# Expert FFN down projection: high and low weight halves taken in one wide matmul, with a two-step evacuation on the vector engine

A Trainium2 kernel in raw Bass, reviewed for correctness before it was run.

## The reference

~~~python
import numpy as np
import jax
import jax.numpy as jnp
def _softmax(x, axis=-1):
    return jax.nn.softmax(x, axis=axis)
def _gelu(x):
    return jax.nn.gelu(x, approximate=True)
def _silu(x):
    return jax.nn.silu(x)
def _sigmoid(x):
    return jax.nn.sigmoid(x)
def _layernorm(x, axis=-1, eps=1e-05):
    m = jnp.mean(x, axis=axis, keepdims=True)
    v = jnp.var(x, axis=axis, keepdims=True)
    return (x - m) / jnp.sqrt(v + eps)
def _scatter_add(tgt, idx, src, axis=0):
    return tgt.at[idx].add(src)
def _segment_sum(src, seg, n):
    return jax.ops.segment_sum(src, seg, n)
kernel_name = 'mk_xattn_ffn_d1_seqx_r8_5c8827'
def setup_inputs(seed: int=0):
    np.random.seed(seed)
    _w = jnp.asarray
    def _rec_inputs():
        import jax
        import jax.numpy as jnp
        _rk = jax.random.key(seed)
        x = -0.0003929 + 0.9999 * jax.random.normal(jax.random.fold_in(_rk, 1), (1, 1024, 128), jnp.float32)
        _lenS = 1024 - jax.random.randint(jax.random.fold_in(_rk, 7), (1,), 0, max(1, 1024 // 4) + 1, jnp.int32)
        _lenS2 = 6404 - jax.random.randint(jax.random.fold_in(_rk, 8), (1,), 0, max(1, 6404 // 4) + 1, jnp.int32)
        _ctx_1024P = jax.random.normal(jax.random.fold_in(_rk, 11), (1, 16, 128), jnp.float32)
        _ctx_1024c = jax.random.dirichlet(jax.random.fold_in(_rk, 511), 0.3 * jnp.ones((16,), jnp.float32), (1, 6404))
        _ctx_1024t = jnp.einsum('bsk,bkd->bsd', _ctx_1024c, _ctx_1024P)
        _ctx_1024t = _ctx_1024t * jax.lax.rsqrt(jnp.mean(jnp.square(_ctx_1024t)) + 1e-12) * 0.953939
        ctx_1024 = -1.39393e-06 + 0.999914 * (_ctx_1024t + 0.3 * jax.random.normal(jax.random.fold_in(_rk, 611), (1, 6404, 128), jnp.float32))
        return (x, ctx_1024)
    x, ctx_1024 = _rec_inputs()
    def _L0_xattn_setup():
        import jax, jax.numpy as jnp
        import numpy as np
        B, C_LEN, Q_LEN, D = (8, 256, 64, 128)
        key = jax.random.key(seed)
        ks = jax.random.split(key, 10)
        scale = 1.0 / np.sqrt(D)
        return {'c': jax.random.normal(ks[0], (B, C_LEN, D), dtype=jnp.float32), 'q': jax.random.normal(ks[1], (B, Q_LEN, D), dtype=jnp.float32), 'w_cq': jax.random.normal(ks[2], (D,), dtype=jnp.float32) * scale, 'b_cq': jax.random.normal(ks[3], (), dtype=jnp.float32) * scale, 'w_c': jax.random.normal(ks[4], (D,), dtype=jnp.float32) * scale, 'b_c': jax.random.normal(ks[5], (), dtype=jnp.float32) * scale, 'w_q': jax.random.normal(ks[6], (D,), dtype=jnp.float32) * scale, 'b_q': jax.random.normal(ks[7], (), dtype=jnp.float32) * scale, 'W_l': jax.random.normal(ks[8], (D, 4 * D), dtype=jnp.float32) * (1.0 / np.sqrt(4 * D)), 'b_l': jax.random.normal(ks[9], (D,), dtype=jnp.float32) * (1.0 / np.sqrt(4 * D))}
    _L0_xattn_all = _L0_xattn_setup()
    _L0_xattn_in = {k: v for k, v in _L0_xattn_all.items() if k in ('w_cq', 'b_cq', 'w_c', 'b_c', 'w_q', 'b_q', 'W_l', 'b_l')}
    del _L0_xattn_all
    def _L0_ffn_setup():
        import jax, jax.numpy as jnp
        import numpy as np
        B, S, H, F, E = (4, 256, 128, 512, 8)
        key = jax.random.key(seed)
        ks = jax.random.split(key, 8)
        s = 1.0 / np.sqrt(H)
        sf = 1.0 / np.sqrt(F)
        return {'x': jax.random.normal(ks[0], (B, S, H), jnp.float32), 'wr': jax.random.uniform(ks[1], (H, E), jnp.float32, -s, s), 'br': jax.random.uniform(ks[2], (E,), jnp.float32, -s, s), 'w1': jax.random.uniform(ks[3], (E, H, F), jnp.float32, -s, s), 'b1': jax.random.uniform(ks[4], (E, F), jnp.float32, -s, s), 'w2': jax.random.uniform(ks[5], (E, F, H), jnp.float32, -sf, sf), 'b2': jax.random.uniform(ks[6], (E, H), jnp.float32, -sf, sf)}
    _L0_ffn_all = _L0_ffn_setup()
    _L0_ffn_in = {k: v for k, v in _L0_ffn_all.items() if k in ('wr', 'br', 'w1', 'b1', 'w2', 'b2')}
    del _L0_ffn_all
    return {'x': x, 'ctx_1024': ctx_1024, 'L0_xattn_w_cq': _L0_xattn_in['w_cq'], 'L0_xattn_b_cq': _L0_xattn_in['b_cq'], 'L0_xattn_w_c': _L0_xattn_in['w_c'], 'L0_xattn_b_c': _L0_xattn_in['b_c'], 'L0_xattn_w_q': _L0_xattn_in['w_q'], 'L0_xattn_b_q': _L0_xattn_in['b_q'], 'L0_xattn_W_l': _L0_xattn_in['W_l'], 'L0_xattn_b_l': _L0_xattn_in['b_l'], 'L0_ffn_wr': _L0_ffn_in['wr'], 'L0_ffn_br': _L0_ffn_in['br'], 'L0_ffn_w1': _L0_ffn_in['w1'], 'L0_ffn_b1': _L0_ffn_in['b1'], 'L0_ffn_w2': _L0_ffn_in['w2'], 'L0_ffn_b2': _L0_ffn_in['b2']}
def reference(x, ctx_1024, L0_xattn_w_cq, L0_xattn_b_cq, L0_xattn_w_c, L0_xattn_b_c, L0_xattn_w_q, L0_xattn_b_q, L0_xattn_W_l, L0_xattn_b_l, L0_ffn_wr, L0_ffn_br, L0_ffn_w1, L0_ffn_b1, L0_ffn_w2, L0_ffn_b2):
    import jax
    import jax.numpy as jnp
    def _L0_xattn_ref(c, q, w_cq, b_cq, w_c, b_c, w_q, b_q, W_l, b_l):
        import jax, jax.numpy as jnp
        import numpy as np
        B, C_LEN, Q_LEN, D = (8, 256, 64, 128)
        cq = jnp.einsum('bcd,bqd,d->bcq', c, q, w_cq) + b_cq
        s = (c @ w_c + b_c)[:, :, None] + (q @ w_q + b_q)[:, None, :] + cq
        a = jax.nn.softmax(s, axis=2)
        c2q_att = jnp.einsum('bcq,bqd->bcd', a, q)
        b_att = jax.nn.softmax(jnp.max(s, axis=2), axis=1)
        q2c_att = jnp.einsum('bc,bcd->bd', b_att, c)[:, None, :]
        x = jnp.concatenate([c, c2q_att, c * c2q_att, c * q2c_att], axis=-1)
        z = x @ W_l.T + b_l
        return z
    def _L0_ffn_ref(x, wr, br, w1, b1, w2, b2):
        import jax, jax.numpy as jnp
        import numpy as np
        B, S, H, F, E = (4, 256, 128, 512, 8)
        scores = jnp.einsum('bsh,he->bse', x, wr) + br
        expert_id = jnp.argmax(scores, axis=-1)
        h = jnp.einsum('bsh,ehf->ebsf', x, w1) + b1[:, None, None, :]
        h = jax.nn.gelu(h, approximate=False)
        y = jnp.einsum('ebsf,efh->ebsh', h, w2) + b2[:, None, None, :]
        one_hot = jax.nn.one_hot(expert_id, E, dtype=x.dtype)
        out = jnp.einsum('ebsh,bse->bsh', y, one_hot)
        return out
    x = x + _L0_xattn_ref(_layernorm(x, axis=-1), ctx_1024, L0_xattn_w_cq, L0_xattn_b_cq, L0_xattn_w_c, L0_xattn_b_c, L0_xattn_w_q, L0_xattn_b_q, L0_xattn_W_l, L0_xattn_b_l)
    x = x + _L0_ffn_ref(_layernorm(x, axis=-1), L0_ffn_wr, L0_ffn_br, L0_ffn_w1, L0_ffn_b1, L0_ffn_w2, L0_ffn_b2)
    return x
_drawn_inputs = setup_inputs
def setup_inputs(seed=0):
    import zlib
    import numpy as np
    out = dict(_drawn_inputs(seed))
    spreads = {}
    factors = {'L0_ffn_b1': 3.742}
    for name, (base, spread) in spreads.items():
        noise = np.random.default_rng([zlib.crc32(name.encode()), seed]).standard_normal(out[name].shape)
        drawn = base * np.exp(spread * noise) if base else spread * noise
        out[name] = jnp.asarray(drawn.astype(out[name].dtype))
    for name, factor in factors.items():
        out[name] = (out[name] * factor).astype(out[name].dtype)
    return out
~~~

## The kernel before

This version passed the check below.

Parts that the change does not touch are left out, as marked.

~~~python
import concourse.bass as bass
from concourse import mybir
from contextlib import ExitStack
import math
F32 = mybir.dt.float32
F16 = mybir.dt.float16
I32 = mybir.dt.int32
ACT = mybir.ActivationFunctionType
ALU = mybir.AluOpType
AX = mybir.AxisListType
P = 128
def build(nc, x, ctxT, ctx, w3, b3, wlT, b_l, wr, br, w1, b1, w2, b2, out):
    N, D = x.shape
    Q = ctx.shape[0]
    E, _, F = w1.shape
    T = N // P
    QT = -(-Q // P)
    QF = Q // P
    QTAIL = Q - QF * P
    QP = QT * P
    FC = F // P
    CH = 512
    NCH = -(-Q // CH)
    GR = 2 * CH
    NG = -(-Q // GR)
    TW = GR // P
    TAILP = QP - (NG - 1) * GR
    GS = 16.0
    LIFT = 14 * math.log(2.0)
    EPS = 1e-5
    WC = E * F // (T // 2)
    NB = T + E - 1
    ROUTE_CONSTS = 17
    NSMALL, NLATE = 2, 4
    ROW = 2 * D + 1
    NOWHERE = 1 << 20
    RING = 3
    BATCHES = ((0, 3), (3, 7), (7, 11), (11, NB))
    XRE = E * F + (F + D) + (F + D) // 2
    LAG = 4
# ... lines 41 to 45 left out
    with es:
        def sb(name, shape, dt=F32):
            return es.enter_context(nc.sbuf_tensor(name, shape, dt))
        def sem(name):
            return es.enter_context(nc.semaphore(name))
# ... lines 51 to 55 left out
        w1p = sb("w1p", [P, 2, E * F], F16)
        w2p = sb("w2p", [P, 2, E * F], F16)
        qTh = sb("qTh", [P, Q], F16)
        qTl = sb("qTl", [P, Q], F16)
        qn = sb("qn", [P, QT, 2, D], F16)
        S = sb("S", [P, Q])
# ... lines 62 to 64 left out
        PT = sb("PT", [P, 2 * QT, P], F16)
# ... lines 66 to 100 left out
        stageN = PT[:, :, :].rearrange("p j c -> p (j c)").bitcast(F32)
        x_re = stageT[:, XRE:XRE + N].rearrange("p (t d) -> p t d", d=D)
        b12 = stageT[:, XRE + N:XRE + N + (F + D) // 2].bitcast(F16)
        pick = stageT[:, E * F:E * F + E * P // 2].bitcast(F16).rearrange("p (e w) -> p e w", w=P)
        empty = stageT[:, E * F + E * P // 2:E * F + E * P // 2 + ROW]
        before = sb("before", [P, P], F16)
        ones16 = sb("ones16", [P, P], F16)
        iota_e = sb("iota_e", [P, E])
        ints = sb("ints", [P, NB * E], I32)
        kedge = sb("kedge", [P, E, T])
        slot_no = sb("slot_no", [P, NB, E])
        tri = sb("tri", [P, E, E])
        token = sb("token", [P, T], I32)
        aT, caT = qTh[:, 0:2 * N].bitcast(F32), qTh[:, 2 * N:4 * N].bitcast(F32)
        pay = qTl[:, 0:2 * T * ROW].bitcast(F32).rearrange("p (t w) -> p t w", w=ROW)
        at = [0]
        def carve(n, dt=F32):
            at[0] += n
            return S[:, at[0] - n:at[0]].bitcast(dt) if dt != F32 else S[:, at[0] - n:at[0]]
        rows = carve(NB * ROW).rearrange("p (b w) -> p b w", w=ROW)
        hf = carve(RING * F).rearrange("p (r f) -> p r f", f=F)
        more = carve(E * T).rearrange("p (a b) -> p a b", b=T)
        rank = carve(T * E).rearrange("p (a b) -> p a b", b=E)
        rsc = carve(T * E).rearrange("p (a b) -> p a b", b=E)
        cand = carve(T * E).rearrange("p (a b) -> p a b", b=E)
        past = carve(NB * E).rearrange("p (a b) -> p a b", b=E)
        oneh = carve(T * E // 2, F16).rearrange("p (a b) -> p a b", b=E)
        nblk, sblk, eblk = carve(E), carve(E), carve(E)
        posf, rmx, bexpf = carve(T), carve(T), carve(NB)
        pos, bexp = carve(T, I32), carve(NB, I32)
        parts_ring = Phl[:, :, :, :].rearrange("p r a w -> p (r a w)")
        hp = parts_ring[:, 0:RING * 2 * F].rearrange("p (r a f) -> p r a f", r=RING, a=2)
        x2n = pay[:, :, 0:D]
        x1 = pay[:, :, D:2 * D]
        x2T = Pf[:, 0, 0:N]
        xTp = Pf[:, 1:3, :].rearrange("p r w -> p (r w)")[:, 0:NB * P].bitcast(F16)\
            .rearrange("p (a b w) -> p a b w", a=2, w=P)
        yf = stageT[:, 0:NB * D].rearrange("p (b d) -> p b d", d=D)
        x_sb = Pf[:, 0, :].rearrange("p (t d) -> p t d", d=D)
        b12f = stageT[0:40, E * F:E * F + F + D]
        b12t = stageT[0:40, E * F + F + D:E * F + F + D + (F + D) // 2].bitcast(F16)
        psS = [es.enter_context(nc.psum_tensor(f"psS{i}", [P, GR], F32)) for i in range(3)]
        psX = es.enter_context(nc.psum_tensor("psX", [P, CH], F32))
        psO = es.enter_context(nc.psum_tensor("psO", [P, CH], F32))
        psA = [psO, psX]
        x_landed = sem("x_landed")
        x_re_landed = sem("x_re_landed")
        x_re_ready = sem("x_re_ready")
        small_landed = sem("small_landed")
        qT_landed = [sem(f"qT_landed{n}") for n in range(NG)]
        qn_landed = [sem(f"qn_landed{n}") for n in range(NG)]
        qtail_landed = sem("qtail_landed")
        late_landed = sem("late_landed")
        w_landed = [sem(f"w_landed{k}") for k in range(T)]
        consts_ready = sem("consts_ready")
        tail_zeroed = sem("tail_zeroed")
        var_ready = sem("var_ready")
        sqrt_ready = sem("sqrt_ready")
        c_ready = sem("c_ready")
        cT_in_psum = sem("cT_in_psum")
        g_ready = sem("g_ready")
        vecs16_ready = sem("vecs16_ready")
        cT_ready = sem("cT_ready")
        late_g_ready = sem("late_g_ready")
        late_gh_ready = sem("late_gh_ready")
        late_gl_ready = sem("late_gl_ready")
        qTh_ready = sem("qTh_ready")
        qTl_ready = sem("qTl_ready")
        qTl_pool_ready = sem("qTl_pool_ready")
        qnh_ready = sem("qnh_ready")
        qn_ready = sem("qn_ready")
        scores_in_psum = sem("scores_in_psum")
# ... lines 173 to 190 left out
        eb_ready = sem("eb_ready")
        q2c_in_psum = sem("q2c_in_psum")
        wc2_ready = sem("wc2_ready")
        aT_in_psum = sem("aT_in_psum")
        caT_ready = sem("caT_ready")
        z_in_psum = sem("z_in_psum")
        x2n_ready = sem("x2n_ready")
        x2T_in_psum = sem("x2T_in_psum")
        x2T_ready = sem("x2T_ready")
        router_in_psum = sem("router_in_psum")
        chosen_ready = sem("chosen_ready")
        ranks_in_psum = sem("ranks_in_psum")
        dve_chain = sem("dve_chain")
        route_consts = sem("route_consts")
        w_high = sem("w_high")
        w_low = sem("w_low")
        b12_landed = sem("b12_landed")
        b12_ready = sem("b12_ready")
        empty_ready = sem("empty_ready")
        slots_emptied = sem("slots_emptied")
        tokens_ready = sem("tokens_ready")
        experts_ready = sem("experts_ready")
        pos_ready = sem("pos_ready")
        rows_sent = sem("rows_sent")
        rows_landed = [sem(f"rows_landed{g}") for g in range(len(BATCHES))]
        xT_in_psum = sem("xT_in_psum")
        xT_high = sem("xT_high")
        xT_low = sem("xT_low")
        h_in_psum = sem("h_in_psum")
        h_high = sem("h_high")
        h_full = sem("h_full")
        h_low = sem("h_low")
        y_in_psum = sem("y_in_psum")
        y_ready = sem("y_ready")
        y_landed = sem("y_landed")
        xs = nc.dram_tensor("rows_by_expert", [NB * P, ROW], F32).ap()
        block = es.enter_context(nc.Block())
        psH = [psS[i][:, 0:CH] for i in range(RING)]
        psY = [psS[i][:, CH:CH + D] for i in range(RING)]
        psXT = [psX, psO]
        H = T // 2
        GROUPS = ((0, H), (H, T - 1), (T - 1, T))
        TURNS = ((0, H), (H, T - 2), (T - 2, T - 1), (T - 1, T))
        aT_psum = [psS[2][:, 0:CH], psS[2][:, CH:GR], psS[2][:, CH:GR], psO[:, 0:P]]
        z_psum = [psS[0][:, 0:CH], psS[1][:, 0:CH], psO[:, P:P + D]]
        x2T_psum = [psS[2][:, 0:CH], psS[2][:, CH:GR]]
        cT_psum = [psO, psX]
        router_psum = psS[0][:, CH:CH + T * E]
        rank_psum, count_psum = psS[0][:, 0:T * E], psS[1][:, 0:E]
        POOL_LOW = (0, 2, 5)
        DVE_LOW = [n for n in range(NG) if n not in POOL_LOW]
        def ctx_rows(n):
            j0, j1 = n * 8, min(n * 8 + 8, QT)
            return stageN[:, j0 * D:j1 * D].rearrange("p (j d) -> p j d", d=D), j0, j1
        LOW_POOL = (3,)
        LOW_DVE = [e for e in range(NG) if e not in LOW_POOL]
        def wait_low(eng, t, e):
            if isinstance(t, int) and t == T - 1:
                eng.wait_ge(low_done, t * len(LOW_DVE) + e + 1)
            elif e in LOW_POOL:
                eng.wait_ge(low_pool_done, t * len(LOW_POOL) + LOW_POOL.index(e) + 1)
            else:
                eng.wait_ge(low_done, t * len(LOW_DVE) + LOW_DVE.index(e) + 1)
        def piece(e):
            n, w = len(tiles(e)), cols(e, GR)[1] - e * GR
            buf = Phl[:, e % 3, :, :] if e < NG - 1 else Ptail[:, :, :]
            return (buf.rearrange("p a w -> p (a w)"), buf[:, 0, 0:w], buf[:, 1, 0:w],
                    PT[:, 2 * e * TW:2 * e * TW + 2 * n, :])
        @block.sync
        def _(sp):
            sp.dma_start(x_sb[:, :, :], x.rearrange("(t p) d -> p t d", p=P)).then_inc(x_landed, 16)
            for n in range(NG):
                a, b = cols(n, GR)
                sp.dma_start(stageT[:, a:b], ctxT[:, a:b]).then_inc(qT_landed[n], 16)
            for n in range(NG):
                j0, j1 = n * 8, min(n * 8 + 8, QF)
# ... lines 267 to 276 left out
            def load_w1(k):
                n = E // H
                sp.dma_start(stageT[:, k * WC:(k + 1) * WC].rearrange("p (e f) -> p e f", f=F),
                             w1[k * n:(k + 1) * n].rearrange("e h f -> h e f")).then_inc(w_landed[k], 16)
            def load_w2(k):
                n = E // H
                sp.wait_ge(w_low, k + 1)
                sp.dma_start(stageT[:, k * WC:(k + 1) * WC].rearrange("p (e k d) -> p e k d", k=FC, d=D),
                             w2[k * n:(k + 1) * n].rearrange("e (k p) d -> p e k d", p=P)).then_inc(w_landed[H + k], 16)
            sp.dma_start(x_re, x.rearrange("(t p) d -> p t d", p=P)).then_inc(x_re_landed, 16)
# ... lines 287 to 299 left out
            for t in range(T):
                for e in range(NG):
# ... lines 302 to 304 left out
                    elif e == 2 and t < 2 + H:
                        load_w2(t - 2)
                if 1 <= t <= NB // RING:
                    sp.wait_ge(empty_ready, 2)
                    sp.dma_start(xs[(t - 1) * RING * P:t * RING * P, :].rearrange("(k p) w -> p k w", p=P),
                                 empty[:, :].unsqueeze(1).broadcast_to([P, RING, ROW])).then_inc(slots_emptied, 16)
            sp.wait_ge(rows_sent, 16 * T)
            for g, (s0, s1) in enumerate(BATCHES):
# ... lines 313 to 315 left out
        def _(pool):
# ... lines 317 to 333 left out
            pool.wait_ge(late_gh_ready, 1)
            nc.gpsimd.tensor_tensor(gl[:, CH:N], g32[:, CH:N], gh[:, CH:N], ALU.subtract).then_inc(late_gl_ready, 1)
            step = [0]
            def then(ins):
# ... lines 338 to 386 left out
            nc.gpsimd.tensor_tensor(x_re, x_re, blr[:, :].unsqueeze(1).broadcast_to([P, T, D]),
                                    ALU.add).then_inc(x_re_ready, 1)
            split(0)
            for t in range(2, T - 1):
# ... lines 391 to 397 left out
            pool.wait_ge(tokens_ready, 1)
            pool.wait_ge(slots_emptied, 16 * (NB // RING))
            pool.wait_ge(pos_ready, 1)
            for t in range(T):
                pool.indirect_dma_start(out=xs, out_offset=bass.IndirectOffsetOnAxis(ap=pos[:, t:t + 1], axis=0),
                                        in_=pay[:, t, :], in_offset=None).then_inc(rows_sent, 16)
            for b in range(NB):
                pool.wait_ge(y_ready, b + 1)
                pool.indirect_dma_start(out=out, out_offset=bass.IndirectOffsetOnAxis(
                                            ap=rows[:, b, 2 * D:ROW].bitcast(I32), axis=0),
                                        in_=yf[:, b, :], in_offset=None, bounds_check=N - 1,
                                        oob_is_err=False).then_inc(y_landed, 16)
            pool.wait_ge(y_landed, 16 * NB)
        @block.scalar
        def _(act):
# ... lines 413 to 420 left out
            for n in range(NG):
# ... lines 422 to 424 left out
                act.wait_ge(qT_landed[n], 16)
                nc.scalar.copy(qTh[:, a:b], stageT[:, a:b]).then_inc(qTh_ready, 1)
            for n in range(NG):
                act.wait_ge(qn_landed[n], 16)
# ... lines 429 to 434 left out
            for h in range(2):
                nc.scalar.copy(cT[:, h * CH:(h + 1) * CH], cT_psum[h][:, :]).then_inc(cT_ready, 1)
            act.wait_ge(vecs16_ready, 1)
            nc.scalar.activation(g32[:, CH:N], cT_psum[1][:, :], ACT.Identity, bias=vecs16[:, 1:2],
                                 scale=vecs16[:, 0:1]).then_inc(late_g_ready, 1)
            act.wait_ge(late_g_ready, 1)
            nc.scalar.copy(gh[:, CH:N], g32[:, CH:N]).then_inc(late_gh_ready, 1)
            def exp_piece(t, e):
                a, b = cols(e, GR)
# ... lines 444 to 449 left out
                nc.scalar.activation(Pf[:, e % 3, 0:b - a], S[:, a:b], ACT.Exp, bias=negb[:, bass.ds(t, 1)],
                                     accum_out=Lp[:, bass.ds(t * NG + e, 1)]).then_inc(exp_done, 1)
            def high(t, e, has_prev):
                act.wait_ge(exp_done, t * NG + e + 1)
# ... lines 454 to 487 left out
            def hidden(b):
                i = b % RING
                act.wait_ge(h_in_psum, b + 1)
                if b >= RING:
                    act.wait_ge(y_in_psum, b - RING + 1)
                    act.wait_ge(h_low, b - RING + 1)
                nc.scalar.activation(hp[:, i, 0, :], psH[i], ACT.Gelu).then_inc(h_high, 1)
                nc.scalar.activation(hf[:, i, :], psH[i], ACT.Gelu).then_inc(h_full, 1)
            x_high(0)
# ... lines 497 to 502 left out
        def _(dve):
# ... lines 504 to 516 left out
            def normalise(src, dst, t0, t1, done):
                r = slice(t0, t1)
                nc.vector.tensor_scalar(sc2[:, r], mv[:, r, 1], EPS, None, ALU.add).then_inc(var_ready, 1)
                norms[0] += 1
                dve.wait_ge(sqrt_ready, norms[0])
# ... lines 522 to 539 left out
            link(nc.vector.tensor_copy(gh[:, 0:CH], g32[:, 0:CH]))
            nc.vector.tensor_tensor(gl[:, 0:CH], g32[:, 0:CH], gh[:, 0:CH], ALU.subtract).then_inc(g_ready, 1)
            statistics(x_sb, H, T)
            normalise(x_sb, c_sb, H, T, c_ready)
# ... lines 544 to 558 left out
            def row_max(u):
# ... lines 560 to 563 left out
                nc.vector.tensor_scalar(negb[:, bass.ds(u, 1)], mx[:, bass.ds(u, 1)], -1.0, LIFT,
                                        ALU.mult, ALU.add).then_inc(negb_ready, 1)
            def low(t, e):
                if e in LOW_POOL and not (isinstance(t, int) and t == T - 1):
# ... lines 568 to 571 left out
            def attended(t, odd):
                nc.vector.tensor_reduce(out=Ls[:, :], in_=Lp[:, bass.ds(t * NG, NG)], axis=AX.X,
                                        op=ALU.add).then_inc(o_small, 1)
                dve.wait_ge(o_small, 3 * t + 1)
                nc.vector.reciprocal(Li[:, :], Ls[:, :]).then_inc(o_small, 1)
# ... lines 577 to 580 left out
                nc.vector.scalar_tensor_tensor(out=a_sb[:, bass.ts(t, D)], in0=psA[odd][:, D:2 * D], scalar=Li[:, :],
                                               in1=otmp[:, :], op0=ALU.mult, op1=ALU.add).then_inc(o_out, 1)
            def step(t, odd, has_prev, has_next):
                for e in range(NG):
# ... lines 585 to 611 left out
            def residual(g):
# ... lines 613 to 616 left out
                link(nc.vector.tensor_tensor(x1[:, t0:t1, :],
                                             z_psum[g][:, 0:(t1 - t0) * D].rearrange("p (t d) -> p t d", d=D),
                                             x_re[:, t0:t1, :], ALU.add))
            def router_operand(h):
                dve.wait_ge(x2T_in_psum, h + 1)
                nc.vector.tensor_copy(x2T[:, h * H * P:(h + 1) * H * P], x2T_psum[h][:, :]).then_inc(x2T_ready, 1)
            dve.wait_ge(max_parts, T)
            dve.wait_ge(row_term_ready, 1)
            link(nc.vector.tensor_tensor(Mrow[:, :], mx[:, :], row_term[:, :], ALU.add))
            nc.vector.tensor_reduce(out=m1[:, :], in_=Mrow[:, :], axis=AX.X, op=ALU.max).then_inc(m1_ready, 1)
            low(T - 1, 0)
            dve.wait_ge(m1T_in_psum, 1)
            nc.vector.tensor_reduce(out=m2[:, :], in_=psS[1][0:1, 0:P], axis=AX.X, op=ALU.max).then_inc(m2_ready, 1)
            transposed(0)
            low(T - 1, 1)
            dve.wait_ge(top_in_psum, 1)
            nc.vector.tensor_scalar(nM[:, :], psS[0][:, CH:CH + 1], -1.0, None, ALU.mult).then_inc(nM_ready, 1)
            transposed(1)
            low(T - 1, 2)
# ... lines 636 to 638 left out
            dve.wait_ge(q2c_in_psum, 1)
            link(nc.vector.reciprocal(Bi[:, :], psS[1][:, CH:CH + 1]))
            link(nc.vector.tensor_tensor(q2c[:, :], psS[0][:, CH:CH + 1], Bi[:, :], ALU.mult))
            dve.wait_ge(late_landed, 16 * NLATE)
            nc.vector.scalar_tensor_tensor(out=wc2[:, :], in0=wl[:, 3, :], scalar=q2c[:, :], in1=wl[:, 0, :],
                                           op0=ALU.mult, op1=ALU.add).then_inc(wc2_ready, 1)
            low(T - 1, 5)
            transposed(2)
# ... lines 647 to 660 left out
            link(nc.vector.tensor_tensor(rsc[:, :, :], router_psum.rearrange("p (t e) -> p t e", e=E),
                                         brs[:, :].unsqueeze(1).broadcast_to([P, T, E]), ALU.add))
            link(nc.vector.tensor_reduce(out=rmx[:, :], in_=rsc[:, :, :], axis=AX.X, op=ALU.max))
            link(nc.vector.tensor_tensor(cand[:, :, :], rsc[:, :, :],
# ... lines 665 to 667 left out
            link(nc.vector.scalar_tensor_tensor(out=cand[:, :, :], in0=cand[:, :, :], scalar=float(E), in1=iob,
                                                op0=ALU.mult, op1=ALU.add))
            link(nc.vector.tensor_reduce(out=rmx[:, :], in_=cand[:, :, :], axis=AX.X, op=ALU.min))
            nc.vector.tensor_tensor(oneh[:, :, :], iob, rmx[:, :].unsqueeze(2).broadcast_to([P, T, E]),
                                    ALU.is_equal).then_inc(chosen_ready, 1)
            dve.wait_ge(ranks_in_psum, 1)
            link(nc.vector.tensor_tensor(more[:, :, :], count_psum.unsqueeze(2).broadcast_to([P, E, T]),
                                         kedge[:, :, :], ALU.is_gt))
            link(nc.vector.tensor_reduce(out=nblk[:, :], in_=more[:, :, :], axis=AX.X, op=ALU.add))
            link(nc.vector.tensor_tensor(more[:, :, :], tri[:, :, :],
                                         nblk[:, :].unsqueeze(1).broadcast_to([P, E, E]), ALU.mult))
            link(nc.vector.tensor_reduce(out=sblk[:, :], in_=more[:, :, :], axis=AX.X, op=ALU.add))
            link(nc.vector.tensor_tensor(rank[:, :, :], rank_psum.rearrange("p (t e) -> p t e", e=E),
                                         sblk[:, :].unsqueeze(1).broadcast_to([P, T, E]), ALU.add))
            link(nc.vector.tensor_tensor(rank[:, :, :], rank[:, :, :], oneh[:, :, :], ALU.mult))
            link(nc.vector.tensor_reduce(out=posf[:, :], in_=rank[:, :, :], axis=AX.X, op=ALU.add))
            nc.vector.tensor_copy(pos[:, :], posf[:, :]).then_inc(pos_ready, 1)
            link(nc.vector.scalar_tensor_tensor(out=eblk[:, :], in0=nblk[:, :], scalar=float(P), in1=sblk[:, :],
                                                op0=ALU.mult, op1=ALU.add))
            link(nc.vector.tensor_tensor(past[:, :, :], eblk[:, :].unsqueeze(1).broadcast_to([P, NB, E]),
                                         slot_no[:, :, :], ALU.is_le))
            link(nc.vector.tensor_reduce(out=bexpf[:, :], in_=past[:, :, :], axis=AX.X, op=ALU.add))
            nc.vector.tensor_scalar(bexp[:, :], bexpf[:, :], float(E - 1), None, ALU.min).then_inc(experts_ready, 1)
            def x_low(g):
                s0, s1 = BATCHES[g]
                dve.wait_ge(xT_high, g + 1)
                nc.vector.tensor_tensor(xTp[:, 1, s0:s1, :],
                                        psXT[g % 2][:, 0:(s1 - s0) * P].rearrange("p (b w) -> p b w", w=P),
                                        xTp[:, 0, s0:s1, :], ALU.subtract).then_inc(xT_low, 1)
            def hidden_low(b):
                i = b % RING
                dve.wait_ge(h_full, b + 1)
                nc.vector.tensor_tensor(hp[:, i, 1, :], hf[:, i, :], hp[:, i, 0, :], ALU.subtract).then_inc(h_low, 1)
            def finish(b):
                dve.wait_ge(y_in_psum, b + 1)
                nc.vector.tensor_tensor(yf[:, b, :], psY[b % RING], rows[:, b, D:2 * D], ALU.add).then_inc(y_ready, 1)
            x_low(0)
            for b in range(NB):
                for g, (s0, _) in enumerate(BATCHES):
                    if g and b == max(s0 - 3, 0):
                        x_low(g)
                hidden_low(b)
                if b >= 2:
                    finish(b - 2)
            finish(NB - 2)
            finish(NB - 1)
        @block.tensor
        def _(pe):
            pe.wait_ge(consts_ready, 3)
            def turn_c(h):
                for t in range(h * H, (h + 1) * H):
                    pe.wait_ge(c_ready, t + 1)
                    last = nc.tensor.transpose(cT_psum[h][:, (t - h * H) * P:(t - h * H + 1) * P], c_sb[:, t, :],
                                               idf[:, :])
                last.then_inc(cT_in_psum, 1)
            turn_c(0)
            def scores(u, c, has_prev):
                a, b = cols(c, CH)
                n = c // 2
                if c % 2 == 0:
                    if n >= 3:
                        pe.wait_ge(scores_out, u * NG + n - 2)
                    elif has_prev and n == 0:
                        pe.wait_ge(scores_out, u * NG)
                dst = psS[n % 3][:, (c % 2) * CH:(c % 2) * CH + b - a]
                g_h, g_l = gh[:, bass.ts(u, P)], gl[:, bass.ts(u, P)]
                nc.tensor.matmul(dst, g_h, qTh[:, a:b], start=True, stop=False)
                nc.tensor.matmul(dst, g_h, qTl[:, a:b], start=False, stop=False)
                last = nc.tensor.matmul(dst, g_l, qTh[:, a:b], start=False, stop=True)
                if c % 2 == 1 or c == NCH - 1:
                    last.then_inc(scores_in_psum, 1)
            def weighted(t, odd, e, has_prev):
                pe.wait_ge(pT_landed[e], 16 * (t + 1))
                if not has_prev:
                    pe.wait_ge(qn_ready, e + 1)
                if has_prev and e == 0 and (not isinstance(t, int) or t > 1):
                    pe.wait_ge(o_out, t - 1)
                n = len(tiles(e))
                for i, j in enumerate(tiles(e)):
                    nc.tensor.matmul(psA[odd][:, 0:2 * D], PT[:, 2 * e * TW + i, :],
                                     qn[:, j, :, :].rearrange("p a d -> p (a d)"),
                                     start=(j == 0), stop=False, skip_group_check=True)
                    last = nc.tensor.matmul(psA[odd][:, 0:D], PT[:, 2 * e * TW + n + i, :], qn[:, j, 0, :],
                                            start=False, stop=(j == QT - 1), skip_group_check=True)
                last.then_inc(pv_done, 1)
            def row_terms():
                pe.wait_ge(cT_ready, 2)
                pe.wait_ge(late_g_ready, 1)
                nc.tensor.matmul(psX[:, 0:T], ones[0:3, :], b3r[:, :], start=True, stop=False, skip_group_check=True)
                for t in range(T):
                    last = nc.tensor.matmul(psX[:, t:t + 1], cT[:, t * P:(t + 1) * P], vecs[:, 2:3],
                                            start=False, stop=(t == T - 1), skip_group_check=True)
                last.then_inc(row_term_in_psum, 1)
            def step(t, odd, has_prev, has_next):
                for e in range(NG):
# ... lines 763 to 772 left out
            for c in range(NCH):
                if c % 2 == 0 and c // 2 in DVE_LOW:
                    pe.wait_ge(qTl_ready, DVE_LOW.index(c // 2) + 1)
                elif c % 2 == 0:
                    pe.wait_ge(qTl_pool_ready, POOL_LOW.index(c // 2) + 1)
                scores(0, c, False)
                if c == 3:
                    turn_c(1)
            step(0, 0, False, True)
            pe.wait_ge(qn_ready, NG)
            pe.wait_ge(row_term_ready, 1)
# ... lines 784 to 787 left out
            def turn_a(g):
# ... lines 789 to 792 left out
                for t in range(t0, t1):
                    last = nc.tensor.transpose(aT_psum[g][:, (t - t0) * P:(t - t0 + 1) * P],
                                               a_sb[:, t * D:(t + 1) * D], idf[:, :])
                last.then_inc(aT_in_psum, 1)
            def linear_a(g):
                t0, t1 = TURNS[g]
# ... lines 799 to 809 left out
            def linear_c(g):
                t0, t1 = GROUPS[g]
                pe.wait_ge(wc2_ready, 1)
                for t in range(t0, t1):
                    last = nc.tensor.matmul(z_psum[g][:, (t - t0) * D:(t - t0 + 1) * D], cT[:, t * P:(t + 1) * P],
                                            wc2[:, :], start=False, stop=(t == t1 - 1), skip_group_check=True)
                last.then_inc(z_in_psum, 1)
            def turn_x2(h):
                pe.wait_ge(x2n_ready, (h + 1) * H)
                for t in range(h * H, (h + 1) * H):
                    last = nc.tensor.transpose(x2T_psum[h][:, (t - h * H) * P:(t - h * H + 1) * P], x2n[:, t, :],
                                               idf[:, :])
                last.then_inc(x2T_in_psum, 1)
            def router(h):
                pe.wait_ge(x2T_ready, h + 1)
                for t in range(h * H, (h + 1) * H):
                    last = nc.tensor.matmul(router_psum[:, t * E:(t + 1) * E], x2T[:, t * P:(t + 1) * P], wrs[:, :],
                                            start=True, stop=True)
                if h == 1:
                    last.then_inc(router_in_psum, 1)
            pe.wait_ge(scores_out, T * NG)
            turn_a(0)
            turn_a(1)
            pe.wait_ge(m1_ready, 1)
            nc.tensor.transpose(psS[1][0:1, 0:P], m1[:, :], idf[:, :]).then_inc(m1T_in_psum, 1)
            weighted(T - 2, 0, 3, True)
            pe.wait_ge(m2_ready, 1)
            nc.tensor.matmul(psS[0][:, CH:CH + 1], ones[0:1, :], m2[:, :], start=True, stop=True)\
                .then_inc(top_in_psum, 1)
            weighted(T - 2, 0, 4, True)
# ... lines 840 to 844 left out
            for t in range(T):
                nc.tensor.matmul(psS[0][:, CH:CH + 1], c_sb[:, t, :], eb[:, t:t + 1], start=(t == 0), stop=(t == T - 1))
            nc.tensor.matmul(psS[1][:, CH:CH + 1], ones[:, :], es1[:, :], start=True, stop=True)\
                .then_inc(q2c_in_psum, 1)
            weighted(T - 1, 1, 0, True)
# ... lines 850 to 865 left out
            pe.wait_ge(chosen_ready, 1)
            nc.tensor.matmul(rank_psum, before[:, :], oneh[:, :, :].rearrange("p t e -> p (t e)"),
                             start=True, stop=False, skip_group_check=True)
            for t in range(T - 1):
                nc.tensor.matmul(rank_psum[:, (t + 1) * E:T * E], ones16[:, :],
                                 oneh[:, t, :].unsqueeze(1).broadcast_to([P, T - 1 - t, E]),
                                 start=False, stop=(t == T - 2), skip_group_check=True)
            for t in range(T):
                last = nc.tensor.matmul(count_psum, ones16[:, :], oneh[:, t, :], start=(t == 0), stop=(t == T - 1))
            last.then_inc(ranks_in_psum, 1)
            def turn(g):
                s0, s1 = BATCHES[g]
                pe.wait_ge(rows_landed[g], 16)
                if g >= 2:
                    pe.wait_ge(xT_low, g - 1)
                for b in range(s0, s1):
                    last = nc.tensor.transpose(psXT[g % 2][:, (b - s0) * P:(b - s0 + 1) * P], rows[:, b, 0:D], idf[:, :])
                last.then_inc(xT_in_psum, 1)
            expert_reg = [pe.alloc_register(f"expert{j}") for j in range(NB)]
            def up(b):
                i, e = b % RING, ex[b]
                g = [s0 <= b < s1 for s0, s1 in BATCHES].index(True)
                pe.wait_ge(xT_low, g + 1)
                if b >= RING:
                    pe.wait_ge(h_full, b - RING + 1)
                for f in range(FC):
                    dst = psH[i][:, f * P:(f + 1) * P]
                    w_h, w_l = (w1p[:, a, bass.ds(e * F + f * P, P)] for a in range(2))
                    nc.tensor.matmul(dst, w_h, xTp[:, 0, b, :], start=True, stop=False)
                    nc.tensor.matmul(dst, w_h, xTp[:, 1, b, :], start=False, stop=False)
                    nc.tensor.matmul(dst, w_l, xTp[:, 0, b, :], start=False, stop=False)
                    last = nc.tensor.matmul(dst, b12[:, f * P:(f + 1) * P],
                                            pick[:, bass.ds(e, 1), :].rearrange("p o w -> p (o w)"),
                                            start=False, stop=True)
                last.then_inc(h_in_psum, 1)
            def down(b):
                i, e = b % RING, ex[b]
                if b >= RING:
                    pe.wait_ge(y_ready, b - RING + 1)
                nc.tensor.matmul(psY[i], pick[:, bass.ds(e, 1), :].rearrange("p o w -> p (o w)"),
                                 b12[:, F:F + D], start=True, stop=False, skip_group_check=True)
                pe.wait_ge(h_high, b + 1)
                for f in range(FC):
                    for a in range(2):
                        nc.tensor.matmul(psY[i], hp[:, i, 0, f * P:(f + 1) * P], w2p[:, a, bass.ds(e * F + f * P, P)],
                                         start=False, stop=False, skip_group_check=True)
                pe.wait_ge(h_low, b + 1)
                for f in range(FC):
                    last = nc.tensor.matmul(psY[i], hp[:, i, 1, f * P:(f + 1) * P],
                                            w2p[:, 0, bass.ds(e * F + f * P, P)],
                                            start=False, stop=(f == FC - 1), skip_group_check=True)
                last.then_inc(y_in_psum, 1)
            pe.wait_ge(b12_ready, 1)
            pe.wait_ge(route_consts, ROUTE_CONSTS)
            pe.wait_ge(w_low, T)
            pe.wait_ge(experts_ready, 1)
            pe.reg_load(expert_reg, bexp[0:1, :])
            ex = [pe.snap(r, min_val=0, max_val=E - 1) for r in expert_reg]
            turn(0)
            up(0)
            turn(1)
            up(1)
            for b in range(NB):
                for g, (s0, _) in enumerate(BATCHES):
                    if g >= 2 and b == s0 - 5:
                        turn(g)
                if b + 2 < NB:
                    up(b + 2)
                down(b)
def kernel(**inputs):
    import numpy as _np
    import concourse.bacc as _bacc
    from concourse import mybir as _mybir
    from concourse.bass_utils import run_bass_kernel_spmd as _run
    a = {k: _np.asarray(v) for k, v in inputs.items()}
    arrays = {
        "in_x": a["x"][0],
        "in_ctxT": a["ctx_1024"][0].T,
        "in_ctx": a["ctx_1024"][0],
        "in_w3": _np.stack([a["L0_xattn_w_cq"], a["L0_xattn_w_q"], a["L0_xattn_w_c"]], axis=1),
        "in_b3": _np.stack([a["L0_xattn_b_cq"], a["L0_xattn_b_c"], a["L0_xattn_b_q"]]),
        "in_wlT": a["L0_xattn_W_l"].T,
# ... lines 948 to 955 left out
    arrays = {k: _np.ascontiguousarray(v) for k, v in arrays.items()}
    nc = _bacc.Bacc("TRN2", target_bir_lowering=False, num_devices=1)
    args = [nc.dram_tensor(k, v.shape, _mybir.dt.from_np(v.dtype), kind="ExternalInput").ap()
            for k, v in arrays.items()]
    args.append(nc.dram_tensor("out_x", arrays["in_x"].shape, _mybir.dt.float32, kind="ExternalOutput").ap())
# ... lines 961 to 964 left out
~~~

## The change

For each block of 128 routed tokens, the down projection multiplies the high part of the hidden activations by both fp16 halves of the second weight matrix. The change does this in one 256-column matmul per 128-row chunk. The high-weight product goes to the first D columns of `psY` and the low-weight product to the next D, so each stationary operand is used once where it was used twice. The bias and the low-activation product are then added to the first half only. The vector engine adds the low-weight half to the residual in a small ring `yt` (`finish_half`), then adds the main half (`finish`), with the low-part subtraction for the next block placed between the two.

~~~diff
--- before.py
+++ after.py
@@ -135,8 +135,9 @@
         x2T = Pf[:, 0, 0:N]
         xTp = Pf[:, 1:3, :].rearrange("p r w -> p (r w)")[:, 0:NB * P].bitcast(F16)\
             .rearrange("p (a b w) -> p a b w", a=2, w=P)
         yf = stageT[:, 0:NB * D].rearrange("p (b d) -> p b d", d=D)
+        yt = stageT[:, NB * D:(NB + RING) * D].rearrange("p (r d) -> p r d", d=D)
         x_sb = Pf[:, 0, :].rearrange("p (t d) -> p t d", d=D)
         b12f = stageT[0:40, E * F:E * F + F + D]
         b12t = stageT[0:40, E * F + F + D:E * F + F + D + (F + D) // 2].bitcast(F16)
         psS = [es.enter_context(nc.psum_tensor(f"psS{i}", [P, GR], F32)) for i in range(3)]
@@ -220,14 +221,15 @@
         h_high = sem("h_high")
         h_full = sem("h_full")
         h_low = sem("h_low")
         y_in_psum = sem("y_in_psum")
+        y_part = sem("y_part")
         y_ready = sem("y_ready")
         y_landed = sem("y_landed")
         xs = nc.dram_tensor("rows_by_expert", [NB * P, ROW], F32).ap()
         block = es.enter_context(nc.Block())
         psH = [psS[i][:, 0:CH] for i in range(RING)]
-        psY = [psS[i][:, CH:CH + D] for i in range(RING)]
+        psY = [psS[i][:, CH:CH + 2 * D] for i in range(RING)]
         psXT = [psX, psO]
         H = T // 2
         GROUPS = ((0, H), (H, T - 1), (T - 1, T))
         TURNS = ((0, H), (H, T - 2), (T - 2, T - 1), (T - 1, T))
@@ -697,20 +699,28 @@
             def hidden_low(b):
                 i = b % RING
                 dve.wait_ge(h_full, b + 1)
                 nc.vector.tensor_tensor(hp[:, i, 1, :], hf[:, i, :], hp[:, i, 0, :], ALU.subtract).then_inc(h_low, 1)
+            def finish_half(b):
+                dve.wait_ge(y_in_psum, b + 1)
+                nc.vector.tensor_tensor(yt[:, b % RING, :], psY[b % RING][:, D:2 * D], rows[:, b, D:2 * D],
+                                        ALU.add).then_inc(y_part, 1)
             def finish(b):
                 dve.wait_ge(y_in_psum, b + 1)
-                nc.vector.tensor_tensor(yf[:, b, :], psY[b % RING], rows[:, b, D:2 * D], ALU.add).then_inc(y_ready, 1)
+                dve.wait_ge(y_part, b + 1)
+                nc.vector.tensor_tensor(yf[:, b, :], psY[b % RING][:, 0:D], yt[:, b % RING, :],
+                                        ALU.add).then_inc(y_ready, 1)
             x_low(0)
             for b in range(NB):
                 for g, (s0, _) in enumerate(BATCHES):
                     if g and b == max(s0 - 3, 0):
                         x_low(g)
+                if b >= 1:
+                    finish_half(b - 1)
                 hidden_low(b)
-                if b >= 2:
-                    finish(b - 2)
-            finish(NB - 2)
+                if b >= 1:
+                    finish(b - 1)
+            finish_half(NB - 1)
             finish(NB - 1)
         @block.tensor
         def _(pe):
             pe.wait_ge(consts_ready, 3)
@@ -901,18 +911,18 @@
             def down(b):
                 i, e = b % RING, ex[b]
                 if b >= RING:
                     pe.wait_ge(y_ready, b - RING + 1)
-                nc.tensor.matmul(psY[i], pick[:, bass.ds(e, 1), :].rearrange("p o w -> p (o w)"),
-                                 b12[:, F:F + D], start=True, stop=False, skip_group_check=True)
                 pe.wait_ge(h_high, b + 1)
                 for f in range(FC):
-                    for a in range(2):
-                        nc.tensor.matmul(psY[i], hp[:, i, 0, f * P:(f + 1) * P], w2p[:, a, bass.ds(e * F + f * P, P)],
-                                         start=False, stop=False, skip_group_check=True)
+                    nc.tensor.matmul(psY[i].rearrange("p (a d) -> p a d", a=2), hp[:, i, 0, f * P:(f + 1) * P],
+                                     w2p[:, :, bass.ds(e * F + f * P, P)],
+                                     start=(f == 0), stop=False, skip_group_check=True)
+                nc.tensor.matmul(psY[i][:, 0:D], pick[:, bass.ds(e, 1), :].rearrange("p o w -> p (o w)"),
+                                 b12[:, F:F + D], start=False, stop=False, skip_group_check=True)
                 pe.wait_ge(h_low, b + 1)
                 for f in range(FC):
-                    last = nc.tensor.matmul(psY[i], hp[:, i, 1, f * P:(f + 1) * P],
+                    last = nc.tensor.matmul(psY[i][:, 0:D], hp[:, i, 1, f * P:(f + 1) * P],
                                             w2p[:, 0, bass.ds(e * F + f * P, P)],
                                             start=False, stop=(f == FC - 1), skip_group_check=True)
                 last.then_inc(y_in_psum, 1)
             pe.wait_ge(b12_ready, 1)
~~~

## The check

The check is the build for the chip, then a run in the instruction-level simulator with its race detector on. The run must end, and the outputs must be finite and agree with the reference within bounds. The ways it can end:

A. it passes
B. a data race: two accesses to the same memory (SBUF, PSUM or DRAM) that nothing orders, a PSUM bank conflict among them
C. a semaphore race: a wait that different increments can meet, or an increment or clear that is not ordered with a wait and can change what the wait sees
D. deadlock or hang: instructions wait on each other for ever, whether the build finds the cycle, the simulator stops, or the run times out
E. NaN or inf turns up in an output or on the way
F. wrong values: finite, but they differ from the reference by more than the check allows
G. a read of memory that was never written or still holds another tile's data, or an access out of bounds
H. the build refuses the kernel: no space, an operand or instruction that the hardware rules do not allow, or a check of the builder such as low-precision accumulation
I. the chip stops the program with an error

## The review, before the run

Numbers used: T=8, E=8, F=512, D=128, FC=4, NB=15, RING=3, ROW=257, Q=6404, WC=1024.

**PSUM accumulation (highest risk).** `psS[i]` is 1024 fp32 wide, two banks. `psH` is the first bank. `psY` is now columns 512–767, inside the second.
- The `f == 0` matmul has `start=True` and covers all 256 columns, so both halves are overwritten and marked written. Nothing later in `down` starts again, so the bias matmul and the four low-activation matmuls accumulate onto columns 0–127.
- Moving the bias after the start is safe because its `start` became False.
- Columns D:2D never see `stop=True`. The passing attention code has the same pattern: `weighted` starts on `psA[odd][:, 0:2 * D]`, stops on `[:, 0:D]` only, and `attended` reads `psA[odd][:, D:2 * D]`. All new `psY` matmuls carry `skip_group_check=True`.

**Operand shapes.** The moving operand `w2p[:, :, bass.ds(e * F + f * P, P)]` is [128, 2, 128] with outer step 4096. The output is split as [128, 2, 128]. That is 256 columns, under 512. A 3-D moving operand already passes in the rank matmul. The largest dynamic end is 7·512+384+128 = 4096, so it stays in its row.

**PSUM reuse.** `down(b)` waits `y_ready >= b-2`, which means `finish(b-3)` is done. `finish` waits `y_part >= b+1`, so `finish_half` of that block has also finished reading. PE cannot write the bank under either read. Earlier users of the second banks (among them scores, `aT_psum`, `x2T_psum`, `router_psum`, the q2c sums) were drained behind waits PE passed before any `down`.

**`yt` placement.** `yf` is `stageT` columns 0–1919 and `yt` is 1920–2303. `pick` starts at 4096, `empty` at 4608, `x_re` at 5056, so nothing visible overlaps. The region held weight chunks 1 and 2. PE passes `pe.wait_ge(w_low, T)` before any `down`, and `finish_half` waits on `y_in_psum`, so staging reads are over, as they already were for `yf`.

**`yt` reuse.** `finish_half(b+3)` rewrites the slot `finish(b)` read. The chain is `finish(b)` → `y_ready` b+1 → `down(b+3)` → `y_in_psum` b+4 → `finish_half(b+3)`. The same-engine read after write is covered by `dve.wait_ge(y_part, b + 1)`.

**Counts.** `finish_half` runs for 0–13 in the loop and 14 after it: 15 increments of `y_part`. `finish` likewise gives 15 increments of `y_ready`, matching Pool's `b + 1` waits. Each semaphore has one incrementing engine.

**Deadlock.** VectorE now waits for `down(b-1)` before `hidden_low(b)`.
- `down(b-1)` needs `h_low` b, from the previous trip, and `y_ready` b-3, from `finish(b-4)` in trip b-3.
- PE issues `up(b+1)` before `down(b-1)`. It needs `h_full` b-1 and its batch's `xT_low`.
- At a batch start s0 = b+1, `x_low` ran in trip s0-3 = b-2. For s0=7, `up(7)` is in PE trip 5 and `x_low(2)` opens VectorE trip 4, which needs only `down(2)`.
- `turn(3)` in PE trip 6 needs `xT_low` 2, reached in VectorE trip 0.
- ACT's `hidden(b)` waits on `y_in_psum` and `h_low` from block b-3.

No cycle appears. ACT's `x_high` placement is not shown, but it is unchanged, and any place the old order allowed stays compatible.

**Vector operands.** Each add takes one PSUM and one SBUF input. `rows` is landed through PE's `rows_landed` wait.

**Numerics.** The sum is still h_high·w_high + h_high·w_low + h_low·w_high + bias + residual. Only the fp32 order of addition differs. Half 0 is the high half, as in `w2p[:, 0, ...]` with the low activations.

Least trusted: the wide matmul with a dynamic offset under an outer dimension and a 3-D PSUM output, then the unstopped half. Both have close precedents in the passing code.

A 0.93, B 0.015, C 0.005, D 0.015, E 0.003, F 0.01, G 0.007, H 0.012, I 0.003

Forecast: A.

## The result

The version passed the check. It also gave the right result on a Trainium2 chip.

## An earlier try

An earlier version of this change failed with a data race:

~~~text
PsumBankConflict: PSUM bank conflict (core 0): DVE READ(psS0) and the earlier PE WRITE(psS0) both use PSUM bank 1, partitions 0-31, and nothing orders them: the earlier instruction is PE instruction #1284 and engine DVE is only synchronized with PE instructions through #1280. Two engines may not access one 2048-byte PSUM bank within the same 32-partition quadrant at the same time, reads included and whether or not their bytes overlap (here partitions 0-127 on PE and 0-127 on DVE): the bank is one single-ported RAM per partition and the hardware does not arbitrate. On trn2 the NEFF runs to completion and NRT reports TRAINIUM_NC_ERROR_TYPE_PSUM_COLLISION (NRT_EXEC_COMPLETED_WITH_ERR, code 1004), a colliding read can return corrupted data and a colliding Activation or DVE write is mostly dropped; measured for every pairing of a PE write, an Activation read or write and a DVE read or write in one block, clean across quadrants and across banks. Order the two with a semaphore wait, or put them on different banks. (neuron-cc's scheduler fences such pairs, in a pass concourse does not run; Tile serializes the accesses to each PSUM bank.)
[cut]
~~~

From that version to this one:

~~~diff
--- before.py
+++ after.py
@@ -216,19 +216,18 @@
         rows_landed = [sem(f"rows_landed{g}") for g in range(len(BATCHES))]
         xT_in_psum = sem("xT_in_psum")
         xT_high = sem("xT_high")
         xT_low = sem("xT_low")
         h_in_psum = sem("h_in_psum")
         h_high = sem("h_high")
         h_full = sem("h_full")
         h_low = sem("h_low")
         y_in_psum = sem("y_in_psum")
-        y_high_in_psum = sem("y_high_in_psum")
         y_part = sem("y_part")
         y_ready = sem("y_ready")
         y_landed = sem("y_landed")
         xs = nc.dram_tensor("rows_by_expert", [NB * P, ROW], F32).ap()
         block = es.enter_context(nc.Block())
         psH = [psS[i][:, 0:CH] for i in range(RING)]
         psY = [psS[i][:, CH:CH + 2 * D] for i in range(RING)]
         psXT = [psX, psO]
         H = T // 2
@@ -696,19 +695,19 @@
                 dve.wait_ge(xT_high, g + 1)
                 nc.vector.tensor_tensor(xTp[:, 1, s0:s1, :],
                                         psXT[g % 2][:, 0:(s1 - s0) * P].rearrange("p (b w) -> p b w", w=P),
                                         xTp[:, 0, s0:s1, :], ALU.subtract).then_inc(xT_low, 1)
             def hidden_low(b):
                 i = b % RING
                 dve.wait_ge(h_full, b + 1)
                 nc.vector.tensor_tensor(hp[:, i, 1, :], hf[:, i, :], hp[:, i, 0, :], ALU.subtract).then_inc(h_low, 1)
             def finish_half(b):
-                dve.wait_ge(y_high_in_psum, b + 1)
+                dve.wait_ge(y_in_psum, b + 1)
                 nc.vector.tensor_tensor(yt[:, b % RING, :], psY[b % RING][:, D:2 * D], rows[:, b, D:2 * D],
                                         ALU.add).then_inc(y_part, 1)
             def finish(b):
                 dve.wait_ge(y_in_psum, b + 1)
                 dve.wait_ge(y_part, b + 1)
                 nc.vector.tensor_tensor(yf[:, b, :], psY[b % RING][:, 0:D], yt[:, b % RING, :],
                                         ALU.add).then_inc(y_ready, 1)
             x_low(0)
             for b in range(NB):
@@ -913,20 +912,19 @@
                 i, e = b % RING, ex[b]
                 if b >= RING:
                     pe.wait_ge(y_ready, b - RING + 1)
                 pe.wait_ge(h_high, b + 1)
                 for f in range(FC):
                     nc.tensor.matmul(psY[i].rearrange("p (a d) -> p a d", a=2), hp[:, i, 0, f * P:(f + 1) * P],
                                      w2p[:, :, bass.ds(e * F + f * P, P)],
                                      start=(f == 0), stop=False, skip_group_check=True)
                 nc.tensor.matmul(psY[i][:, 0:D], pick[:, bass.ds(e, 1), :].rearrange("p o w -> p (o w)"),
-                                 b12[:, F:F + D], start=False, stop=False,
-                                 skip_group_check=True).then_inc(y_high_in_psum, 1)
+                                 b12[:, F:F + D], start=False, stop=False, skip_group_check=True)
                 pe.wait_ge(h_low, b + 1)
                 for f in range(FC):
                     last = nc.tensor.matmul(psY[i][:, 0:D], hp[:, i, 1, f * P:(f + 1) * P],
                                             w2p[:, 0, bass.ds(e * F + f * P, P)],
                                             start=False, stop=(f == FC - 1), skip_group_check=True)
                 last.then_inc(y_in_psum, 1)
             pe.wait_ge(b12_ready, 1)
             pe.wait_ge(route_consts, ROUTE_CONSTS)
             pe.wait_ge(w_low, T)
~~~

## Which parts matter

Each of these was run through the same check:

- the change without its part at lines 905 to 914 (from `nc.tensor.matmul(psY[i], pick[:, bass.ds(e, 1), :].rearrange("p o w ->`) of the kernel before: was refused by the build ("AssertionError: matmul output free dimension mismatch: expected 128 (rhs free dimension), but got 256 /   line 971, in kernel: build(nc, *args) /   line 724, in build: @block.tensor")

## Why

**Bank order inside one block.** This is where the earlier try failed. There, `finish_half` waited on `y_high_in_psum`, which the bias matmul incremented. PE then still had the four low-activation matmuls into `psY[i][:, 0:D]` to issue, while VectorE read `psY[...][:, D:2 * D]`.

The columns are disjoint, but they share a bank. `psS[i]` has 1024 fp32 columns and a bank holds 512. `psY` is `psS[i][:, CH:CH + 2 * D]`, columns 512 to 767, so all of it lies in the second bank. The tool reported "PSUM bank 1" on `psS0`, "whether or not their bytes overlap".

Now `finish_half` waits on `dve.wait_ge(y_in_psum, b + 1)`. The last low matmul makes that increment, so no write of that block is left to meet the read. The diff between the versions is this semaphore alone, so the pair of runs decides the point.

**Bank order across blocks.** `down(b)` rewrites the bank after `pe.wait_ge(y_ready, b - RING + 1)`, which is `finish(b-3)`. `finish` in turn waits `dve.wait_ge(y_part, b + 1)`, so both reads are over. PE has by then also passed the `h_low` wait in `down(b-1)`, met by `hidden_low(b-1)`, which VectorE issues after `finish(b-3)`, so `y_ready` is not the only wait that orders these reads.

**Accumulation.** Only the wide matmul at `f == 0` starts. The bias, which used to start the group, now has `start=False` and follows the wide matmuls. Left with `start=True`, it would have overwritten columns 0 to 127 and lost the main product (not run).

**Width.** `psY` and `down` have to change together. With the old matmuls kept at the part left out, the build refused: "expected 128 (rhs free dimension), but got 256". That run shows the shapes depend on each other; it says nothing about values.

**The ring `yt`.** It takes columns 1920 to 2303 of `stageT`, between the end of `yf` and the start of `pick` at 4096. A slot is rewritten by `finish_half(b+3)`, which needs `down(b+3)`, which needs `finish(b)`. Without the `y_part` wait in `finish`, its read of `yt` would follow VectorE's own write with no wait on that write between them (not run).

**Progress.** In a VectorE trip the order is `finish_half(b - 1)`, `hidden_low(b)`, `finish(b - 1)`. `down(b-1)` needs `h_low` at b, which the trip before has posted. Suppose `finish_half(b)` stood before `hidden_low(b)`. VectorE would wait first for `y_in_psum` b+1, and the `h_low` b+1 that `down(b)` needs would come only from the later `hidden_low(b)`. Each would wait for the other (not run).

**Not settled.** No run varies the start flag, the `yt` columns or the `y_part` wait, so these rest on reading the code. No timing is shown. Both VectorE adds now wait on the same `y_in_psum` value, so neither can overlap the low-activation matmuls of its own block; what that costs is unknown.

## On a chip

The version gave the right result on a Trainium2 chip, so this run leaves no open question about its values for the inputs it was given. The run settles neither speed nor other routings, since expert offsets are read from `bexp` at run time. By the Trainium skill, "PSUM — Partial Sum Buffer", the hardware does not arbitrate a bank shared by two engines, so the safety there rests on semaphore waits such as the one on `y_in_psum` in `finish_half`.

## The review in hindsight

The forecast was right. One sound step was the chain under PSUM reuse: "`finish` waits `y_part >= b+1`, so `finish_half` of that block has also finished reading. PE cannot write the bank under either read." With the start flags and the trip-by-trip deadlock count, it closes several risks with lines of code.

One real gap remains. That chain covers the next `down` in the same ring slot. It does not cover the writes of the same block: the four low-activation matmuls against the `finish_half` read of the neighbouring columns. The earlier try failed at exactly that pair. The review does cite the wait that closes it, "`finish_half` waits on `y_in_psum`", but to show that weight staging in `stageT` is over, and again in the chain for `yt` reuse, not for this pair. It had already placed `psY` inside one bank, so one more sentence would have closed it.

The place it trusted least, the wide matmul's shape, built and ran without complaint.

## What to carry to other kernels

When an evacuation is split so that part of a PSUM result is read early, check banks, not columns. A read of finished columns still conflicts with matmuls that write other columns of the same 2 KiB bank in the same 32-partition quadrant when nothing orders the two, as the earlier try showed. Check that the reader's wait is met no earlier than the last matmul into that bank before the read, and check too that the next matmul into the bank is ordered after the read. When an accumulation group is reordered, check that only the first matmul issued starts it, since the Trainium skill, "PSUM — Partial Sum Buffer", says a start clears the written bits of the whole bank in the quadrants it writes.
